# A change to a kernel

A Trainium2 kernel in Tile for eight cores. Each change is traced through the code before it is run; then its result is given, and at the end why.

## The inputs

From the reference program:

~~~python
kernel_name = 'mk_metaformer_d2_conv_nhwc128_02ee6d'
~~~

The reference program's inputs, by name, type and shape, before any split over the cores:

~~~text
x: bfloat16 [1, 256, 256, 128]
L0_conv_ln_scale: bfloat16 [128]
L0_conv_ln_bias: bfloat16 [128]
L0_conv_Wq: bfloat16 [128, 128]
L0_conv_Wk: bfloat16 [128, 128]
L0_conv_Wv: bfloat16 [128, 128]
L0_conv_Wb: bfloat16 [128, 4]
L0_conv_Wg: bfloat16 [128, 128]
L0_conv_Wo: bfloat16 [128, 128]
L0_ffn_W: bfloat16 [128, 128]
L0_ffn_V: bfloat16 [128, 128]
L0_ffn_gamma: bfloat16 [128]
L0_ffn_beta: bfloat16 [128]
L1_conv_ln_w: bfloat16 [128]
L1_conv_ln_b: bfloat16 [128]
L1_conv_W1: bfloat16 [256, 256]
L1_conv_b1: bfloat16 [256]
L1_conv_W2: bfloat16 [64, 64]
L1_conv_b2: bfloat16 [64]
L1_conv_W3: bfloat16 [4, 4]
L1_conv_b3: bfloat16 [4]
L1_conv_We: bfloat16 [128, 128]
L1_conv_be: bfloat16 [128]
L1_ffn_router_w: bfloat16 [128, 8]
L1_ffn_router_b: bfloat16 [8]
L1_ffn_expert_w: bfloat16 [8, 128, 128]
L1_ffn_expert_b: bfloat16 [8, 128]
~~~

## The kernel

This version passes the check below.

~~~python
from contextlib import ExitStack
from concourse import mybir
import concourse.bass as bass
from concourse.replica_groups import get_cc_xor_peer_info
import numpy as np
F32 = mybir.dt.float32
F16 = mybir.dt.float16
BF = mybir.dt.bfloat16
I32 = mybir.dt.int32
AF = mybir.ActivationFunctionType
OP = mybir.AluOpType
AX = mybir.AxisListType
GRP = [list(range(8))]
FTHR = 0.0
VMAX = 3900.0
CS = 15.8
KW = 8
CL = 16
NCH = 512
NCHS = 512
def input_shard_spec():
    return {"x": (None, ("core_a", "core_b", "hbm"), None, None)}
def _consts():
    g = np.arange(256)
    ah, aw = g // 16, g % 16
    r2 = np.zeros((64, 256), np.float32)
    r2[(ah // 2) * 8 + aw // 2, g] = 1
    k2 = (ah % 2) * 2 + aw % 2
    m2 = (k2[:, None] == k2[None, :]).astype(np.float32)
    r3 = np.zeros((4, 256), np.float32)
    r3[(ah // 8) * 2 + aw // 8, g] = 1
    k3 = (ah % 8) * 8 + aw % 8
    m3 = (k3[:, None] == k3[None, :]).astype(np.float32)
    sel = np.zeros((8, 16), np.float32)
    for r in range(8):
        if r > 0:
            sel[r, r - 1] = 1
            sel[r, 8] = 1
    return r2, m2, r3, m3, sel
class Ker:
    def __init__(self, tc, ins, outs, flag):
        self.tc, self.nc, self.ins, self.out, self.flag = tc, tc.nc, ins, outs[0], flag
        r2n, m2n, r3n, m3n, seln = _consts()
        it = self.nc.inline_tensor
        self.consts = [it(a, name=n) for a, n in ((r2n, "c_r2"), (m2n, "c_m2"), (r3n, "c_r3"), (m3n, "c_m3"), (seln, "c_sel"))]
    def rsqrt(self, pool, v, n, tag):
        nc = self.nc
        yi = pool.tile([128, n], I32, name=tag + "yi")
        nc.vector.tensor_scalar(out=yi[:], in0=v.bitcast(I32), scalar1=1, scalar2=None, op0=OP.logical_shift_right)
        nc.vector.tensor_scalar(out=yi[:], in0=yi[:], scalar1=-1, scalar2=0x5F3759DF, op0=OP.mult, op1=OP.add)
        y = yi[:].bitcast(F32)
        t = pool.tile([128, n], F32, name=tag + "t")
        r = pool.tile([128, n], F32, name=tag + "r")
        for it in range(2):
            nc.vector.tensor_tensor(out=t[:], in0=y, in1=y, op=OP.mult)
            nc.vector.tensor_tensor(out=t[:], in0=t[:], in1=v, op=OP.mult)
            nc.vector.tensor_scalar(out=t[:], in0=t[:], scalar1=-0.5, scalar2=1.5, op0=OP.mult, op1=OP.add)
            nc.vector.tensor_tensor(out=r[:], in0=t[:], in1=y, op=OP.mult)
            y = r[:]
        return r
    def ln_stats(self, pool, src, n, mul, eps, tag):
        nc = self.nc
        st = pool.tile([128, n, 6], F32, name=tag + "st")
        for t in range(n):
            nc.vector.bn_stats(out=st[:, t, :], in_=src[t])
        mean = pool.tile([128, n], F32, name=tag + "mean")
        var = pool.tile([128, n], F32, name=tag + "var")
        d = pool.tile([128, n], F32, name=tag + "d")
        nb = pool.tile([128, n], F32, name=tag + "nb")
        nc.gpsimd.tensor_tensor(out=mean[:], in0=st[:, :, 1], in1=st[:, :, 4], op=OP.add)
        nc.gpsimd.tensor_tensor(out=d[:], in0=st[:, :, 1], in1=st[:, :, 4], op=OP.subtract)
        nc.vector.tensor_tensor(out=var[:], in0=st[:, :, 2], in1=st[:, :, 5], op=OP.add)
        nc.gpsimd.tensor_tensor(out=d[:], in0=d[:], in1=d[:], op=OP.mult)
        nc.vector.tensor_scalar(out=var[:], in0=var[:], scalar1=mul / 128.0, scalar2=eps, op0=OP.mult, op1=OP.add)
        nc.vector.tensor_scalar(out=d[:], in0=d[:], scalar1=0.25 * mul, scalar2=None, op0=OP.mult)
        nc.vector.tensor_tensor(out=var[:], in0=var[:], in1=d[:], op=OP.add)
        nc.gpsimd.tensor_scalar(out=mean[:], in0=mean[:], scalar1=0.5, scalar2=None, op0=OP.mult)
        r = self.rsqrt(pool, var[:], n, tag)
        nc.vector.tensor_tensor(out=nb[:], in0=mean[:], in1=r[:], op=OP.mult)
        nc.vector.tensor_scalar(out=nb[:], in0=nb[:], scalar1=-1.0, scalar2=None, op0=OP.mult)
        return mean, r, nb
    def norm(self, eng, out, in_, mean, r, nb, t):
        nc = self.nc
        if eng in "vp":
            (nc.vector if eng == "v" else nc.gpsimd).tensor_scalar(out=out, in0=in_, scalar1=mean[:, t : t + 1], scalar2=r[:, t : t + 1], op0=OP.subtract, op1=OP.mult)
        else:
            nc.scalar.activation(out=out, in_=in_, func=AF.Identity, scale=r[:, t : t + 1], bias=nb[:, t : t + 1])
    def evac(self, k, out, in_):
        if k % 2 == 0:
            self.nc.vector.tensor_copy(out=out, in_=in_)
        else:
            self.nc.scalar.activation(out=out, in_=in_, func=AF.Copy)
    def run(self, safe):
        tc, nc, ins = self.tc, self.nc, self.ins
        mm = nc.tensor.matmul
        V, S, P = nc.vector, nc.scalar, nc.gpsimd
        d_r2, d_m2, d_r3, d_m3, d_sel = self.consts
        sfx = "_safe" if safe else ""
        pid = nc.sync.partition_id()
        with tc.sbuf_pool(name="cst" + sfx, bufs=1) as cp, tc.sbuf_pool(name="wk" + sfx, bufs=2) as wk, tc.sbuf_pool(name="big" + sfx, bufs=1) as bg:
            stk = ExitStack()
            pp = stk.enter_context(tc.psum_pool(name="ps" + sfx, bufs=2))
            psM = lambda dt=F32, n=512: pp.tile([128, n], dt, name="o", tag="o")
            psO = psM
            psT = lambda dt=F16, n=1024: pp.tile([128, n], dt, name="m", tag="m", bufs=1)
            psG = lambda: pp.tile([128, 512], F32, name="gr", tag="gram", bufs=1)
            psS = lambda: pp.tile([128, 1024], F32, name="s", tag="s")
            x = bg.tile([128, 32, 2, 128], BF, name="x", tag="X")
            xd = ins["x"][0].rearrange("i (p e) c -> p i e c", e=2)
            for g in range(4):
                nc.sync.dma_start(out=x[:, g * 8 : g * 8 + 8], in_=xd[:, g * 8 : g * 8 + 8])
            def load(nm, shape, view=None):
                t = cp.tile(shape, BF, name="ld_" + nm)
                nc.scalar.dma_start(out=t[:], in_=view if view is not None else ins[nm][:, :])
                return t
            def col(nm, n=128):
                t = cp.tile([n, 1], BF, name="ldc_" + nm)
                nc.scalar.dma_start(out=t[:], in_=ins[nm][:].rearrange("(c o) -> c o", o=1))
                f = cp.tile([n, 1], F32, name="ldf_" + nm)
                P.tensor_copy(out=f[:], in_=t[:])
                return t, f
            Wq, Wk, Wv, Wg, Wo = (load("L0_conv_" + n, [128, 128]) for n in ("Wq", "Wk", "Wv", "Wg", "Wo"))
            Wb = load("L0_conv_Wb", [128, 4])
            _, ls = col("L0_conv_ln_scale")
            lb, _ = col("L0_conv_ln_bias")
            Wf = load("L0_ffn_W", [128, 128])
            Vf = load("L0_ffn_V", [128, 128])
            _, gam = col("L0_ffn_gamma")
            _, bet = col("L0_ffn_beta")
            idf = cp.tile([128, 128], F32, name="idf")
            P.memset(idf[:], 1.0)
            P.affine_select(out=idf[:], in_=idf[:], pattern=[[-1, 128]], compare_op=OP.is_equal, fill=0.0, base=0, channel_multiplier=1)
            idh = cp.tile([128, 128], F16, name="idh")
            idb = cp.tile([128, 128], BF, name="idb")
            V.tensor_copy(out=idh[:], in_=idf[:])
            V.tensor_copy(out=idb[:], in_=idf[:])
            ones32 = cp.tile([128, 32], BF, name="ones32")
            P.memset(ones32[:], 2.0**-41)
            ncs = cp.tile([128, 1], F32, name="ncs")
            P.memset(ncs[:], -CS)
            oneh = cp.tile([128, 128], F16, name="oneh")
            P.memset(oneh[:], 1.0)
            onef = cp.tile([128, 1], F32, name="onef")
            P.memset(onef[:], 1.0)
            sc = 1.0 / 32**0.5
            wq, wk_, wg = (cp.tile([128, 128], F16, name="h" + n) for n in ("wq", "wk", "wg"))
            wvb = cp.tile([128, 132], F16, name="hwvb")
            wv, wb = wvb[:, 0:128], wvb[:, 128:132]
            V.tensor_scalar(out=wq[:], in0=Wq[:], scalar1=ls[:], scalar2=sc, op0=OP.mult, op1=OP.mult)
            for a, b_ in ((wk_[:], Wk), (wv, Wv), (wg[:], Wg), (wb, Wb)):
                V.tensor_scalar(out=a, in0=b_[:], scalar1=ls[:], scalar2=None, op0=OP.mult)
            wo = cp.tile([128, 128], BF, name="hwo")
            V.tensor_scalar(out=wo[:], in0=Wo[:], scalar1=2.0**-41, scalar2=None, op0=OP.mult)
            pq = psM()
            mm(pq[:, 0:1], lhsT=Wq[:], rhs=lb[:], start=True, stop=True)
            mm(pq[:, 1:2], lhsT=Wg[:], rhs=lb[:], start=True, stop=True)
            qb = cp.tile([128, 1], F32, name="qb")
            gb = cp.tile([128, 1], F32, name="gb")
            V.tensor_scalar(out=qb[:], in0=pq[:, 0:1], scalar1=sc, scalar2=None, op0=OP.mult)
            V.tensor_copy(out=gb[:], in_=pq[:, 1:2])
            mm(pq[:, 2:3], lhsT=Wv[:], rhs=lb[:], start=True, stop=True)
            vbc = cp.tile([128, 1], F32, name="vbc")
            V.tensor_copy(out=vbc[:], in_=pq[:, 2:3])
            wov = cp.tile([128, 128], F16, name="hwov")
            V.tensor_scalar(out=wov[:], in0=Wo[:], scalar1=vbc[:], scalar2=None, op0=OP.mult)
            znT = bg.tile([128, 64, 128], F16, name="znT", tag="A")
            qT = bg.tile([128, 32, 256], F16, name="qT", tag="B")
            kT = bg.tile([128, 32, 256], F16, name="kT", tag="C")
            tg = bg.tile([128, 32, 256], F16, name="tg", tag="E")
            vt = bg.tile([128, 64, 128], F16, name="vt", tag="D")
            bsend = bg.tile([128, 4, 2, 32], F16, name="bsend")
            for g in range(4):
                zn = wk.tile([128, 16, 128], F16, name="zn", tag="lnA")
                src = [x[:, g * 8 + t // 2, t % 2, :] for t in range(16)]
                mean, r, nb = self.ln_stats(wk, src, 16, 1 + 1e-5, 1e-11, "ln")
                for t in range(16):
                    self.norm("v" if t % 2 else "a", zn[:, t, :], src[t], mean, r, nb, t)
                for h in range(2):
                    pt = psM(F16, 1024)
                    for t in range(8):
                        nc.tensor.transpose(pt[:, t * 128 : t * 128 + 128], zn[:, h * 8 + t, :], idh[:])
                    t0 = g * 16 + h * 8
                    self.evac(h, znT[:, t0 : t0 + 8, :], pt[:].rearrange("p (t c) -> p t c", t=8))
                for h in range(4):
                    t0 = g * 16 + h * 4
                    pt = psS()
                    for t in range(4):
                        c0 = (t // 2) * 512 + (t % 2) * 132
                        mm(pt[:, c0 : c0 + 132], lhsT=znT[:, t0 + t, :], rhs=wvb[:], start=True, stop=True)
                    pt4 = pt[:].rearrange("p (a f) -> p a f", a=2)[:, :, 0:264].rearrange("p a (b c) -> p a b c", b=2)
                    self.evac(h, vt[:, t0 : t0 + 4, :].rearrange("p (a b) c -> p a b c", a=2), pt4[:, :, :, 0:128])
                    self.evac(h + 1, bsend[:].rearrange("p h e i -> p i e h")[:, t0 // 2 : t0 // 2 + 2], pt4[:, :, :, 128:132])
            brecv = wk.tile([128, 8, 256], F16, name="brecv", tag="srecv", bufs=1)
            with tc.collective(replica_groups=GRP, shared_outs=[brecv[:]], sems=1) as cc:
                inc = cc.remote_dma_broadcast_einops(brecv[:], bsend[:].rearrange("p h e i -> p (h e i)"), remote_sem=cc.sems[0], repeat="R p f -> S p R f")
                cc.wait_inc(cc.sems[0], inc, acquire=[brecv[:]])
            bT = bg.tile([128, 4, 2, 256], F16, name="bT", tag="bT")
            for h in range(4):
                for ej in range(2):
                    V.tensor_copy(
                        out=bT[:, h, :, ej * 128 : ej * 128 + 128].rearrange("p e (R m) -> p R e m", R=8),
                        in_=brecv[:].rearrange("p R (h e m f) -> p R h e m f", h=4, e=2, m=16)[:, :, h, :, :, ej],
                    )
            znf = znT[:].rearrange("p t c -> p (t c)")
            gsigs = []
            for n in range(16):
                c0 = slice(n * 512, n * 512 + 512)
                pt = psS()
                mm(pt[:, 0:512], lhsT=wq[:], rhs=znf[:, c0], start=True, stop=True)
                mm(pt[:, 512:1024], lhsT=wk_[:], rhs=znf[:, c0], start=True, stop=True)
                V.tensor_scalar(out=qT[:].rearrange("p i j -> p (i j)")[:, c0], in0=pt[:, 0:512], scalar1=qb[:], scalar2=None, op0=OP.add)
                self.evac(n, kT[:].rearrange("p i j -> p (i j)")[:, c0], pt[:, 512:1024])
                pg = psM()
                mm(pg[:], lhsT=wg[:], rhs=znf[:, c0], start=True, stop=True)
                gsig = S.activation(out=tg[:].rearrange("p i j -> p (i j)")[:, c0], in_=pg[:], func=AF.Sigmoid, bias=gb[:])
                gsigs.append(gsig)
            x1 = bg.tile([128, 64, 128], F16, name="x1", tag="F")
            xt = bg.tile([128, CL, NCH + 1], F16, name="xt", tag="G")
            gram = psG()
            nosync = mybir.DependencyInfo(mybir.DependencyClass.NoSync, mybir.DependencyReason.DATA)
            pl_ = S.preload_act_table_set("natural_log_exp_and_others")
            for sg in gsigs:
                tc.add_manual_dep(pl_.ins, sg.ins.name, nosync, reason="table order")
            pes, pos = {}, {}
            acc = cp.tile([128, 64], F32, name="acc")
            def scores(i, hp):
                ps = psS()
                for h2 in range(2):
                    mm(ps[:, h2 * 512 : h2 * 512 + 512], lhsT=idh[:], rhs=bT[:, hp * 2 + h2].rearrange("p e j -> p (e j)"), start=True, stop=True)
                for kt in range(2):
                    for h2 in range(2):
                        h = hp * 2 + h2
                        c0 = h2 * 512 + kt * 256
                        mm(ps[:, c0 : c0 + 256], lhsT=kT[32 * h : 32 * h + 32, i, kt * 128 : kt * 128 + 128], rhs=qT[32 * h : 32 * h + 32, i, :], start=False, stop=True, skip_group_check=True)
                pe = pes[i, hp] = wk.tile([128, 2, 2, 256], BF, name="pe", tag="pe", bufs=4)
                ex = S.activation(out=pe[:].rearrange("p a b c -> p (a b c)"), in_=ps[:], func=AF.Exp, bias=ncs[:], accum_out=acc[:, i * 2 + hp : i * 2 + hp + 1])
                tc.add_manual_dep(ex.ins, pl_.ins.name, nosync, reason="table order")
            def values(i):
                pe = [pes.pop((i, 0)), pes.pop((i, 1))]
                po = pos[i] = psO()
                for kt in range(2):
                    for h in range(4):
                        mm(po[32 * h : 32 * h + 32, 0:256], lhsT=vt[:, i * 2 + kt, 32 * h : 32 * h + 32], rhs=pe[h // 2][:, h % 2, kt, :], start=(kt == 0), stop=(kt == 1), skip_group_check=True)
                for kt in range(2):
                    for h in range(4):
                        mm(po[32 * h : 32 * h + 32, 256:512], lhsT=ones32[:], rhs=pe[h // 2][:, h % 2, kt, :], start=(kt == 0), stop=(kt == 1), skip_group_check=True)
            def finish_row(i):
                po = pos.pop(i)
                a = wk.tile([128, 256], F32, name="att")
                V.tensor_scalar(out=a[:], in0=po[:, 256:512], scalar1=2.0**63, scalar2=2.0**-63, op0=OP.min, op1=OP.max)
                S.activation(out=a[:], in_=a[:], func=AF.Ln)
                S.activation(out=a[:], in_=a[:], func=AF.Exp, scale=-1.0)
                V.tensor_tensor(out=a[:], in0=po[:, 0:256], in1=a[:], op=OP.mult)
                o = wk.tile([128, 256], BF, name="oT")
                P.tensor_tensor(out=o[:], in0=tg[:, i, :], in1=a[:], op=OP.mult)
                return po, o
            def project(i, po, o):
                for e in range(2):
                    ce = slice(e * 128, e * 128 + 128)
                    mm(po[:, ce], lhsT=tg[:, i, ce], rhs=wov[:], start=True, stop=False)
                    mm(po[:, ce], lhsT=o[:, ce], rhs=wo[:], start=False, stop=True)
                V.tensor_tensor(out=x1[:, i * 2 : i * 2 + 2, :], in0=po[:, 0:256].rearrange("p (e c) -> p e c", e=2), in1=x[:, i], op=OP.add)
            def ln2(i0):
                st = wk.tile([128, 8, 6], F32, name="l2st")
                for t in range(8):
                    V.bn_stats(out=st[:, t, :], in_=x1[:, i0 * 2 + t, :])
                mean, var, d = (wk.tile([128, 8], F32, name="l2" + n_) for n_ in ("mean", "var", "d"))
                P.tensor_tensor(out=mean[:], in0=st[:, :, 1], in1=st[:, :, 4], op=OP.add)
                P.tensor_tensor(out=d[:], in0=st[:, :, 1], in1=st[:, :, 4], op=OP.subtract)
                P.tensor_tensor(out=var[:], in0=st[:, :, 2], in1=st[:, :, 5], op=OP.add)
                P.tensor_tensor(out=d[:], in0=d[:], in1=d[:], op=OP.mult)
                P.tensor_scalar(out=mean[:], in0=mean[:], scalar1=0.5, scalar2=None, op0=OP.mult)
                P.tensor_scalar(out=d[:], in0=d[:], scalar1=32.0, scalar2=128.0 * 1e-5, op0=OP.mult, op1=OP.add)
                P.tensor_tensor(out=var[:], in0=var[:], in1=d[:], op=OP.add)
                S.activation(out=var[:], in_=var[:], func=AF.Ln, scale=1.0 / 128)
                S.activation(out=var[:], in_=var[:], func=AF.Exp, scale=-0.5)
                xn = wk.tile([128, 8, 129], F16, name="xn", tag="xn", bufs=2)
                P.memset(xn[:, :, 128:129], 1.0)
                for t in range(8):
                    eng = V if t % 2 else P
                    eng.tensor_scalar(out=xn[:, t, 0:128], in0=x1[:, i0 * 2 + t, :], scalar1=mean[:, t : t + 1], scalar2=var[:, t : t + 1], op0=OP.subtract, op1=OP.mult)
                return xn
            def tr2(i0, xn):
                pt = psT()
                for t in range(8):
                    tt = i0 * 2 + t
                    nc.tensor.transpose(pt[:, t * 128 : t * 128 + 128], xn[:, t, 0:128], idh[:])
                    mm(gram[:, 0:129], lhsT=xn[:, t, 0:128], rhs=xn[:, t, :], start=(tt == 0), stop=(tt == 63), skip_group_check=True)
                for k in range(4):
                    ii = i0 + k
                    V.tensor_copy(
                        out=xt[:, :, 1 + ii * 16 : 17 + ii * 16].rearrange("p (m e) q -> p e q m", e=2),
                        in_=pt[:, k * 256 : k * 256 + 256].rearrange("p (e q m) -> p e q m", e=2, q=16),
                    )
            wof = cp.tile([128, 128], F16, name="hwof") if safe else None
            if safe:
                V.tensor_copy(out=wof[:], in_=Wo[:])
            def safe_row(i):
                po = psO()
                for jt in range(2):
                    cj = slice(jt * 128, jt * 128 + 128)
                    for h in range(4):
                        ps = psS()
                        for kt in range(2):
                            mm(ps[:, kt * 128 : kt * 128 + 128], lhsT=bT[:, h, kt, cj], rhs=idh[:], start=True, stop=True)
                        mm(ps[:, 512:768], lhsT=qT[32 * h : 32 * h + 32, i, cj], rhs=kT[32 * h : 32 * h + 32, i, :], start=True, stop=True)
                        sb = wk.tile([128, 256], F32, name="att")
                        V.tensor_copy(out=sb[:], in_=ps[:, 0:256])
                        V.tensor_tensor(out=sb[:], in0=sb[:], in1=ps[:, 512:768], op=OP.add)
                        m = wk.tile([128, 1], F32, name="smax")
                        V.tensor_reduce(out=m[:], in_=sb[:], axis=AX.X, op=OP.max)
                        V.tensor_scalar(out=sb[:], in0=sb[:], scalar1=m[:], scalar2=None, op0=OP.subtract)
                        S.activation(out=sb[:], in_=sb[:], func=AF.Exp)
                        V.tensor_reduce(out=m[:], in_=sb[:], axis=AX.X, op=OP.add)
                        V.reciprocal(out=m[:], in_=m[:])
                        pn = wk.tile([128, 256], F16, name="oT")
                        V.tensor_scalar(out=pn[:], in0=sb[:], scalar1=m[:], scalar2=None, op0=OP.mult)
                        pt = psT()
                        for kt in range(2):
                            nc.tensor.transpose(pt[:, kt * 128 : kt * 128 + 128], pn[:, kt * 128 : kt * 128 + 128], idh[:])
                        pe = wk.tile([128, 2, 128], F16, name="pe", tag="pe", bufs=4)
                        V.tensor_copy(out=pe[:].rearrange("p a c -> p (a c)"), in_=pt[:, 0:256])
                        for kt in range(2):
                            mm(po[32 * h : 32 * h + 32, cj], lhsT=vt[:, i * 2 + kt, 32 * h : 32 * h + 32], rhs=pe[:, kt, :], start=(kt == 0), stop=(kt == 1), skip_group_check=True)
                o = wk.tile([128, 256], F16, name="oT")
                V.tensor_tensor(out=o[:], in0=po[:, 0:256], in1=tg[:, i, :], op=OP.mult)
                px = psO()
                for e in range(2):
                    ce = slice(e * 128, e * 128 + 128)
                    mm(px[:, ce], lhsT=tg[:, i, ce], rhs=wov[:], start=True, stop=False)
                    mm(px[:, ce], lhsT=o[:, ce], rhs=wof[:], start=False, stop=True)
                V.tensor_tensor(out=x1[:, i * 2 : i * 2 + 2, :], in0=px[:, 0:256].rearrange("p (e c) -> p e c", e=2), in1=x[:, i], op=OP.add)
            if safe:
                for i in range(32):
                    safe_row(i)
                    if i % 4 == 3:
                        tr2(i - 3, ln2(i - 3))
            fin, lns = {}, {}
            for u in range(0 if safe else 64 + 16):
                i, kt = u // 2, u % 2
                if i < 32:
                    scores(i, kt)
                if kt == 1 and 1 <= i < 33:
                    values(i - 1)
                if kt == 1 and 0 <= i - 1 < 32:
                    fin[i - 1] = finish_row(i - 1)
                if kt == 0 and 0 <= i - 3 < 32:
                    project(i - 3, *fin.pop(i - 3))
                    if (i - 3) % 4 == 3:
                        lns[i - 6] = ln2(i - 6)
                if kt == 1 and (i - 8) in lns:
                    tr2(i - 8, lns.pop(i - 8))
            assert not lns and not fin
            NS = 129 + KW // 2
            ssend = wk.tile([128, NS], F32, name="ssend", bufs=1)
            V.tensor_copy(out=ssend[:, 0:129], in_=gram[:, 0:129])
            V.tensor_copy(out=ssend[:, 129:NS].bitcast(F16), in_=xt[:, CL - KW : CL, NCH])
            srecv = wk.tile([128, 8, NS], F32, name="srecv", tag="srecv", bufs=1)
            with tc.collective(replica_groups=GRP, shared_outs=[srecv[:]], sems=1) as cc:
                inc = cc.remote_dma_broadcast_einops(srecv[:], ssend[:], remote_sem=cc.sems[0], repeat="R p f -> S p R f")
                cc.wait_inc(cc.sems[0], inc, acquire=[srecv[:]])
            sel = cp.tile([128, 16], F32, name="sel")
            nc.sync.dma_start(out=sel[:], in_=d_sel[bass.ds(pid, 1), :].broadcast_to([128, 16]))
            hm = wk.tile([128, KW, 8], F32, name="hm")
            V.tensor_tensor(out=hm[:], in0=srecv[:, :, 129:NS].bitcast(F16).rearrange("p r k -> p k r"), in1=sel[:, 0:8].rearrange("p (o r) -> p o r", o=1).broadcast_to([128, KW, 8]), op=OP.mult)
            with nc.allow_low_precision(reason="one-hot pick"):
                V.tensor_reduce(out=xt[:, CL - KW : CL, 0], in_=hm[:], axis=AX.X, op=OP.add)
            gs = wk.tile([128, 129], F32, name="gs", bufs=1)
            V.tensor_reduce(out=gs[:], in_=srecv[:, :, 0:129].rearrange("p r f -> p f r"), axis=AX.X, op=OP.add)
            V.tensor_scalar(out=gs[:], in0=gs[:], scalar1=1.0 / 65536, scalar2=None, op0=OP.mult)
            good = cp.tile([128, 2], F32, name="good")
            if not safe:
                fz = wk.tile([128, 129], F32, name="fz", bufs=1)
                V.tensor_scalar(out=fz[:], in0=gs[:], scalar1=0.0, scalar2=0.0, op0=OP.mult, op1=OP.is_equal)
                V.tensor_reduce(out=good[:, 0:1], in_=fz[:], axis=AX.X, op=OP.min)
            WfT = cp.tile([128, 128], F32, name="WfT")
            pw = psM(BF, 1024)
            nc.tensor.transpose(pw[:, 0:128], Wf[:], idb[:])
            nc.tensor.transpose(pw[:, 128:256], Vf[:], idb[:])
            V.tensor_copy(out=WfT[:], in_=pw[:, 0:128])
            VT = cp.tile([128, 128], BF, name="VT")
            V.tensor_copy(out=VT[:], in_=pw[:, 128:256])
            p1 = psM()
            mm(p1[:, 0:128], lhsT=gs[:, 0:128], rhs=WfT[:], start=True, stop=True)
            mm(p1[:, 128:129], lhsT=WfT[:], rhs=gs[:, 128:129], start=True, stop=True)
            pr = wk.tile([128, 128], F32, name="pr")
            V.tensor_tensor(out=pr[:], in0=p1[:, 0:128], in1=WfT[:], op=OP.mult)
            mw = wk.tile([128, 1], F32, name="mw")
            V.tensor_copy(out=mw[:], in_=p1[:, 128:129])
            p2 = psM()
            mm(p2[:, 0:1], lhsT=pr[:], rhs=onef[:], start=True, stop=True)
            vv = wk.tile([128, 1], F32, name="vv")
            V.tensor_tensor(out=vv[:], in0=mw[:], in1=mw[:], op=OP.mult)
            V.tensor_tensor(out=vv[:], in0=p2[:, 0:1], in1=vv[:], op=OP.subtract)
            V.tensor_scalar(out=vv[:], in0=vv[:], scalar1=0.0, scalar2=1e-5, op0=OP.max, op1=OP.add)
            ra = self.rsqrt(wk, vv[:], 1, "bn")
            av = wk.tile([128, 1], F32, name="av")
            V.tensor_tensor(out=av[:], in0=ra[:], in1=gam[:], op=OP.mult)
            bb = wk.tile([128, 1], F32, name="bb")
            V.tensor_tensor(out=bb[:], in0=av[:], in1=mw[:], op=OP.mult)
            V.tensor_tensor(out=bb[:], in0=bet[:], in1=bb[:], op=OP.subtract)
            ws = wk.tile([128, 128], F16, name="ws")
            V.tensor_scalar(out=ws[:], in0=Wf[:], scalar1=av[:], scalar2=None, op0=OP.mult)
            pw2 = psM(F16, 1024)
            nc.tensor.transpose(pw2[:, 0:128], ws[:], idh[:])
            wsT = wk.tile([128, 128], F16, name="wsT")
            V.tensor_copy(out=wsT[:], in_=pw2[:, 0:128])
            ys = bg.tile([128, NCH, CL], F16, name="ys", tag="A")
            if not safe:
                yw = [wk.tile([128, NCH], F16, name=f"yw{q}", bufs=1) for q in range(2)]
                V.memset(yw[0][:], 0.5)
                for t in range(-KW, CL):
                    for gr in range(2):
                        c0 = gr * 256
                        pz = psS()
                        off = 1 if t >= 0 else 0
                        mm(pz[:, 0:256], lhsT=wsT[:], rhs=xt[:, t % CL, off + c0 : off + c0 + 256], start=True, stop=False)
                        k = t + KW
                        prev = yw[k % 2][:, c0 : c0 + 256] if t <= 0 else ys[:, c0 : c0 + 256, t - 1]
                        mm(pz[:, 0:256], lhsT=VT[:], rhs=prev, start=False, stop=True)
                        dst = yw[(k + 1) % 2][:, c0 : c0 + 256] if t < 0 else ys[:, c0 : c0 + 256, t]
                        S.activation(out=dst, in_=pz[:, 0:256], func=AF.Sigmoid, bias=bb[:])
                        if t == -1 and gr == 0:
                            V.tensor_tensor(out=yw[(k + 1) % 2][:, 0:1], in0=yw[(k + 1) % 2][:, 0:1], in1=sel[:, 8:9], op=OP.mult)
            else:
                yb = wk.tile([128, CL], F16, name="yb", bufs=1)
                V.memset(yb[:], 0.0)
                for rnd in range(8):
                    with tc.For_i(0, NCHS, 1) as ci:
                        for t in range(CL):
                            pz = psS()
                            mm(pz[:, 0:1], lhsT=wsT[:], rhs=xt[:, t, bass.ds(ci + 1, 1)], start=True, stop=False)
                            mm(pz[:, 0:1], lhsT=VT[:], rhs=yb[:, (t - 1) % CL : (t - 1) % CL + 1], start=False, stop=True)
                            S.activation(out=yb[:, t : t + 1], in_=pz[:, 0:1], func=AF.Sigmoid, bias=bb[:])
                        V.tensor_copy(out=ys[:, bass.ds(ci, 1), :].rearrange("p o t -> p (o t)"), in_=yb[:])
                    if rnd < 7:
                        es = wk.tile([128, 1], F32, name="es", bufs=1)
                        er = wk.tile([128, 8], F32, name="er", bufs=1)
                        V.tensor_copy(out=es[:], in_=yb[:, CL - 1 : CL])
                        with tc.collective(replica_groups=GRP, shared_outs=[er[:]], sems=1) as cc:
                            inc = cc.remote_dma_broadcast_einops(er[:], es[:], remote_sem=cc.sems[0], repeat="R p f -> S p (R f)")
                            cc.wait_inc(cc.sems[0], inc, acquire=[er[:]])
                        ec = wk.tile([128, 8], F32, name="ec", bufs=1)
                        V.tensor_tensor(out=ec[:], in0=er[:], in1=sel[:, 0:8], op=OP.mult)
                        V.tensor_reduce(out=es[:], in_=ec[:], axis=AX.X, op=OP.add)
                        V.tensor_copy(out=yb[:, CL - 1 : CL], in_=es[:])
            stk.close()
            stk = ExitStack()
            pp = stk.enter_context(tc.psum_pool(name="pt" + sfx, bufs=2))
            psY = lambda: pp.tile([128, 512], F32, name="y", tag="y", bufs=4)
            x2 = bg.tile([128, 2, 8, 2, 256], F16, name="x2", tag="E")
            x2t = x2[:].rearrange("p a s b (e c) -> p (a s b e) c", e=2)
            for n in range(8):
                pt = psM(F16, 1024)
                for t in range(8):
                    tt = n * 8 + t
                    i, e = tt // 2, tt % 2
                    nc.tensor.transpose(pt[:, t * 128 : t * 128 + 128], ys[:, i * 16 : i * 16 + 16, :].rearrange("p q m -> p (q m)")[:, e : 256 : 2], idh[:])
                V.tensor_tensor(out=x2t[:, n * 8 : n * 8 + 8, :], in0=pt[:].rearrange("p (t c) -> p t c", t=8), in1=x1[:, n * 8 : n * 8 + 8, :], op=OP.add)
            land2 = nc.dram_tensor("land2" + sfx, [2, 8, 2, 128, 256], F16)
            xg = bg.tile([128, 2, 2, 16, 128], F16, name="xg", tag="A")
            with tc.collective(replica_groups=GRP, shared_outs=[land2[:, :, :, :, :]], sems=2) as cc:
                tot = [0, 0]
                for be in range(2):
                    for al in range(2):
                        tot[be] += cc.remote_dma_broadcast_einops(land2[be, :, al], x2[:, al, :, be, :], remote_sem=cc.sems[be], rearrange="R p S f -> S R p f")
                for be in range(2):
                    cc.wait_inc(cc.sems[be], tot[be], acquire=[land2[be]])
                    for gt in range(2):
                        nc.sync.dma_start(
                            out=xg[:, gt, be].rearrange("p w c -> p (w c)"),
                            in_=land2[be, gt * 4 : gt * 4 + 4].rearrange("r a p f -> (r a p f)").rearrange("(q f) -> q f", q=128),
                        )
            if not safe:
                kb = wk.tile([128, 32], F32, name="kb", bufs=1)
                V.tensor_reduce(out=kb[:], in_=kT[:], axis=AX.X, op=OP.add)
                kblk = wk.tile([128, 4, 288], F16, name="kblk", bufs=1)
                P.memset(kblk[:], 0.0)
                for h in range(4):
                    hs = slice(32 * h, 32 * h + 32)
                    V.tensor_scalar(out=kblk[hs].rearrange("p a (b s) -> p a b s", s=36)[:, :, :, h], in0=kb[hs].rearrange("p (a b) -> p a b", a=4), scalar1=1.0 / 256, scalar2=None, op0=OP.mult)
                bi = wk.tile([128, 4, 128], F16, name="bi", bufs=1)
                P.memset(bi[:], 0.0)
                for h in range(4):
                    P.memset(bi[:, h].rearrange("p (q f) -> p q f", f=4)[:, :, h], 1.0 / 256)
                pj = psG()
                for h in range(4):
                    for kt in range(2):
                        mm(pj[:, 0:256], lhsT=bi[:, h, :], rhs=bT[:, h, kt, :], start=(h + kt == 0), stop=True, skip_group_check=True)
                for a in range(4):
                    for b in range(8):
                        mm(pj[32 * a : 32 * a + 32, 0:256], lhsT=kblk[:, a, b * 32 : b * 32 + 32], rhs=qT[:, a * 8 + b, :], start=False, stop=True, skip_group_check=True)
                ms = wk.tile([128, 2], F32, name="ms", bufs=1)
                mr = wk.tile([128, 16], F32, name="mr", bufs=1)
                V.tensor_reduce(out=ms[:, 0:1], in_=pj[:, 0:256], axis=AX.X, op=OP.min)
                V.tensor_reduce(out=ms[:, 1:2], in_=acc[:], axis=AX.X, op=OP.max)
                V.tensor_scalar(out=ms[:, 0:1], in0=ms[:, 0:1], scalar1=CS - 20.7, scalar2=None, op0=OP.is_ge)
                V.tensor_scalar(out=ms[:, 1:2], in0=ms[:, 1:2], scalar1=2.0**96, scalar2=None, op0=OP.is_le)
                with tc.collective(replica_groups=GRP, shared_outs=[mr[:]], sems=1) as cc:
                    inc = cc.remote_dma_broadcast_einops(mr[:], ms[:], remote_sem=cc.sems[0], repeat="R p f -> S p (R f)")
                    cc.wait_inc(cc.sems[0], inc, acquire=[mr[:]])
                V.tensor_reduce(out=ms[:, 0:1], in_=mr[:], axis=AX.X, op=OP.min)
                V.tensor_tensor(out=good[:, 0:1], in0=good[:, 0:1], in1=ms[:, 0:1], op=OP.mult)
                gv = None
                for k in range(5):
                    pv = psM()
                    mm(pv[:, 0:128], lhsT=(Vf if k == 0 else gv)[:], rhs=(Vf if k == 0 else gv)[:], start=True, stop=True)
                    gv = wk.tile([128, 128], F32, name="gv")
                    V.tensor_copy(out=gv[:], in_=pv[:, 0:128])
                gq = wk.tile([128, 128], F32, name="pr")
                V.tensor_tensor(out=gq[:], in0=gv[:], in1=gv[:], op=OP.mult)
                V.tensor_reduce(out=good[:, 1:2], in_=gq[:], axis=AX.X, op=OP.add)
                pf_ = psM()
                mm(pf_[0:1, 0:2], lhsT=onef[:], rhs=good[:], start=True, stop=True)
                g2 = wk.tile([1, 2], F32, name="g2", bufs=1)
                V.tensor_scalar(out=g2[:, 0:1], in0=pf_[0:1, 0:1], scalar1=127.5, scalar2=None, op0=OP.is_ge)
                V.tensor_scalar(out=g2[:, 1:2], in0=pf_[0:1, 1:2], scalar1=VMAX, scalar2=None, op0=OP.is_le)
                V.tensor_tensor(out=g2[:, 0:1], in0=g2[:, 0:1], in1=g2[:, 1:2], op=OP.mult)
                V.tensor_scalar(out=self.flag[:], in0=g2[:, 0:1], scalar1=0.5, scalar2=FTHR, op0=OP.is_lt, op1=OP.add)
            W1 = [load("L1_conv_W1", [128, 256], None if False else ins["L1_conv_W1"][k * 128 : k * 128 + 128, :]) for k in range(1)]
            W1b = cp.tile([128, 256], BF, name="ld_W1b")
            nc.scalar.dma_start(out=W1b[:], in_=ins["L1_conv_W1"][128:256, :])
            W1 = [W1[0], W1b]
            W2 = load("L1_conv_W2", [64, 64])
            W3 = load("L1_conv_W3", [4, 4])
            We = load("L1_conv_We", [128, 128])
            b1 = cp.tile([128, 2], BF, name="ld_b1")
            nc.scalar.dma_start(out=b1[:], in_=ins["L1_conv_b1"][:].rearrange("(t p) -> p t", p=128), allow_slow_non_contiguous=True)
            b2, _ = col("L1_conv_b2", 64)
            b3, _ = col("L1_conv_b3", 4)
            R2 = cp.tile([64, 256], BF, name="R2")
            P.dma_start(out=R2[:], in_=d_r2[:, :])
            R3 = cp.tile([4, 256], BF, name="R3")
            P.dma_start(out=R3[:], in_=d_r3[:, :])
            mk2 = cp.tile([128, 2, 256], BF, name="mk2")
            P.dma_start(out=mk2[:], in_=d_m2[:, :].rearrange("(t p) g -> p t g", p=128))
            mk3 = cp.tile([128, 2, 256], BF, name="mk3")
            P.dma_start(out=mk3[:], in_=d_m3[:, :].rearrange("(t p) g -> p t g", p=128))
            pa = psM(BF, 1024)
            nc.tensor.transpose(pa[0:64, 0:64], W2[:], idb[0:64, 0:64])
            nc.tensor.transpose(pa[:, 128:256], We[:], idb[:])
            W2T = cp.tile([64, 64], BF, name="W2T")
            V.tensor_copy(out=W2T[:], in_=pa[0:64, 0:64])
            WeT = cp.tile([128, 128], F16, name="WeT")
            V.tensor_copy(out=WeT[:], in_=pa[:, 128:256])
            pu = psM()
            mm(pu[0:64, 0:256], lhsT=W2T[:], rhs=R2[:], start=True, stop=True)
            U2 = cp.tile([64, 256], BF, name="U2")
            V.tensor_copy(out=U2[:], in_=pu[0:64, 0:256])
            pu3 = psM()
            mm(pu3[0:4, 0:256], lhsT=W3[:], rhs=R3[:], start=True, stop=True)
            U3 = cp.tile([4, 256], BF, name="U3")
            V.tensor_copy(out=U3[:], in_=pu3[0:4, 0:256])
            M2 = cp.tile([128, 2, 256], BF, name="M2")
            M3T = cp.tile([128, 2, 256], BF, name="M3T")
            for (R, U, mk, dst) in ((R2, U2, mk2, M2), (R3, U3, mk3, M3T)):
                for t in range(2):
                    pm = psM()
                    mm(pm[:, 0:256], lhsT=R[:, t * 128 : t * 128 + 128], rhs=U[:], start=True, stop=True)
                    V.tensor_tensor(out=dst[:, t, :], in0=pm[:, 0:256], in1=mk[:, t, :], op=OP.mult)
            AT = cp.tile([128, 2, 256], F16, name="AT")
            MT = cp.tile([128, 2, 256], F16, name="MT")
            for (L, Rr, dst) in ((None, M3T, AT), (W1, AT, MT)):
                for t in range(2):
                    pm = psM()
                    for q in range(2):
                        lh = M2[:, q, t * 128 : t * 128 + 128] if L is None else L[q][:, t * 128 : t * 128 + 128]
                        mm(pm[:, 0:256], lhsT=lh, rhs=Rr[:, q, :], start=(q == 0), stop=(q == 1))
                    V.tensor_copy(out=dst[:, t, :], in_=pm[:, 0:256])
            b2e = cp.tile([128, 2], BF, name="b2e")
            pm = psM()
            for t in range(2):
                mm(pm[:, t : t + 1], lhsT=R2[:, t * 128 : t * 128 + 128], rhs=b2[:], start=True, stop=True)
            V.tensor_copy(out=b2e[:], in_=pm[:, 0:2])
            pbc = psM()
            for q in range(2):
                mm(pbc[0:1, 0:256], lhsT=b1[:, q : q + 1], rhs=AT[:, q, :], start=(q == 0), stop=False)
            for q in range(2):
                mm(pbc[0:1, 0:256], lhsT=b2e[:, q : q + 1], rhs=M3T[:, q, :], start=False, stop=False)
            mm(pbc[0:1, 0:256], lhsT=b3[:], rhs=R3[:], start=False, stop=True)
            bc = cp.tile([1, 256], F16, name="bc")
            V.tensor_copy(out=bc[:], in_=pbc[0:1, 0:256])
            pse = psM()
            mm(pse[0:1, 0:128], lhsT=oneh[:, 0:1], rhs=WeT[:], start=True, stop=True)
            sWe = cp.tile([1, 128], F16, name="sWe")
            V.tensor_copy(out=sWe[:], in_=pse[0:1, 0:128])
            beR = cp.tile([33, 128], BF, name="beR")
            cbL = cp.tile([128, 2, 128], F16, name="cbL")
            cbR = cp.tile([128, 2, 128], F16, name="cbR")
            P.memset(cbL[:], 0.0)
            P.memset(cbR[:], 0.0)
            P.memset(cbL[32:33], 1.0)
            P.tensor_copy(out=cbL[0:1].rearrange("p t c -> p (t c)"), in_=bc[:])
            nc.scalar.dma_start(out=beR[32:33, :], in_=ins["L1_conv_be"][:].rearrange("(o c) -> o c", o=1))
            for t in range(2):
                P.tensor_copy(out=cbR[0:1, t, :], in_=sWe[:])
                P.tensor_copy(out=cbR[32:33, t, :], in_=beR[32:33, :])
            def rowb(nm, n=128):
                t = cp.tile([128, n], BF, name="rb_" + nm)
                nc.scalar.dma_start(out=t[:], in_=ins[nm][:].rearrange("(o c) -> o c", o=1).broadcast_to([128, n]))
                return t
            lw = rowb("L1_conv_ln_w")
            lbb = rowb("L1_conv_ln_b")
            u = bg.tile([128, 2, 2, 16, 128], F16, name="u", tag="D")
            x3 = bg.tile([128, 2, 2, 16, 128], F16, name="x3", tag="E")
            def ln3(b, hf):
                w0 = hf * 8
                src = [xg[:, t // 8, b, w0 + t % 8, :] for t in range(16)]
                mean, r, nb = self.ln_stats(wk, src, 16, 1 + 1e-5, 1e-11, "ln")
                h = wk.tile([128, 16, 128], F16, name="h3", tag="lnA")
                for t in range(16):
                    self.norm("v" if t % 2 else ("a" if t % 4 else "p"), h[:, t, :], src[t], mean, r, nb, t)
                V.tensor_tensor(out=h[:], in0=h[:], in1=lw[:].rearrange("p (o c) -> p o c", o=1).broadcast_to([128, 16, 128]), op=OP.mult)
                for g in range(2):
                    P.tensor_tensor(out=h[:, g * 8 : g * 8 + 8], in0=h[:, g * 8 : g * 8 + 8], in1=lbb[:].rearrange("p (o c) -> p o c", o=1).broadcast_to([128, 8, 128]), op=OP.add)
                    S.activation(out=u[:, g, b, w0 : w0 + 8, :], in_=h[:, g * 8 : g * 8 + 8], func=AF.Gelu)
            def mix(b, hf):
                for w2 in range(hf * 4, hf * 4 + 4):
                    pm = psY()
                    for k in range(2):
                        for gt in range(2):
                            mm(pm[:, k * 256 : k * 256 + 256], lhsT=u[:, gt, b, w2 * 2 + k, :], rhs=MT[:, gt, :], start=(gt == 0), stop=(gt == 1))
                    mT = wk.tile([128, 2, 2, 128], F16, name="mT")
                    self.evac(1, mT[:].rearrange("p a b c -> p (a b c)"), pm[:, 0:512])
                    pc = psM()
                    for kt in range(2):
                        mm(pc[:, kt * 256 : kt * 256 + 256], lhsT=cbL[:, kt, :], rhs=cbR[:].rearrange("p t c -> p (t c)"), start=True, stop=True)
                        for k in range(2):
                            c0 = (kt * 2 + k) * 128
                            mm(pc[:, c0 : c0 + 128], lhsT=mT[:, k, kt, :], rhs=WeT[:], start=False, stop=True, skip_group_check=True)
                    V.tensor_tensor(out=x3[:, :, b, w2 * 2 : w2 * 2 + 2, :], in0=pc[:].rearrange("p (a k c) -> p a k c", a=2, k=2), in1=xg[:, :, b, w2 * 2 : w2 * 2 + 2, :], op=OP.add)
            Ew = cp.tile([128, 8, 128], BF, name="Ew")
            nc.scalar.dma_start(out=Ew[:], in_=ins["L1_ffn_expert_w"][:, :, :].rearrange("e d c -> d e c"))
            Eb = cp.tile([128, 128], BF, name="Ebp")
            P.memset(Eb[:], 0.0)
            nc.scalar.dma_start(out=Eb[0:8, :], in_=ins["L1_ffn_expert_b"][:, :])
            gTs = [bg.tile([128, 16, 128], F16, name="gT0", tag="bT"), wk.tile([128, 16, 128], F16, name="gT1", tag="srecv", bufs=1)]
            for q in range(2):
                P.memset(gTs[q][:], 0.0)
            Rw = load("L1_ffn_router_w", [128, 8])
            rb = rowb("L1_ffn_router_b", 8)
            rbt = cp.tile([128, 8], F32, name="rbt")
            P.iota(rbt[:].bitcast(I32), pattern=[[1, 8]], base=0, channel_multiplier=0)
            rbi = cp.tile([128, 8], F32, name="rbi")
            V.tensor_scalar(out=rbi[:], in0=rbt[:].bitcast(I32), scalar1=-1e-6, scalar2=None, op0=OP.mult)
            V.tensor_tensor(out=rbi[:], in0=rbi[:], in1=rb[:], op=OP.add)
            ot = bg.tile([128, 2, 2, 16, 128], BF, name="ot", tag="X")
            ov = self.out[0].rearrange("(k a s b) (aw u f) c -> k b a aw s u (f c)", k=2, a=8, s=8, aw=16, u=2)
            def route(b, hf):
                w0 = hf * 8
                src = [x3[:, t // 8, b, w0 + t % 8, :] for t in range(16)]
                mean, r, nb = self.ln_stats(wk, src, 16, 1.0, 1e-5, "ln")
                xn4 = wk.tile([128, 16, 128], F16, name="xn4", tag="lnA")
                xnT = wk.tile([128, 16, 128], F16, name="xnT")
                for t in range(16):
                    self.norm("v" if t % 2 else "a", xn4[:, t, :], src[t], mean, r, nb, t)
                for q in range(2):
                    pt = psM(F16, 1024)
                    for t in range(8):
                        nc.tensor.transpose(pt[:, t * 128 : t * 128 + 128], xn4[:, q * 8 + t, :], idh[:])
                    self.evac(q, xnT[:, q * 8 : q * 8 + 8, :], pt[:].rearrange("p (t c) -> p t c", t=8))
                pl = psM()
                for t in range(16):
                    mm(pl[:, t * 8 : t * 8 + 8], lhsT=xnT[:, t, :], rhs=Rw[:], start=True, stop=True)
                L = wk.tile([128, 16, 8], F32, name="L")
                D = wk.tile([128, 16, 8], F32, name="D")
                m1 = wk.tile([128, 16], F32, name="m1")
                g1 = wk.tile([128, 16], F32, name="g1")
                bc8 = lambda a_: a_[:].rearrange("p (t o) -> p t o", o=1).broadcast_to([128, 16, 8])
                V.tensor_tensor(out=L[:], in0=pl[:, 0:128].rearrange("p (t e) -> p t e", e=8), in1=rbi[:].rearrange("p (o e) -> p o e", o=1).broadcast_to([128, 16, 8]), op=OP.add)
                V.tensor_reduce(out=m1[:], in_=L[:], axis=AX.X, op=OP.max)
                V.tensor_tensor(out=D[:], in0=L[:], in1=bc8(m1), op=OP.subtract)
                V.tensor_scalar(out=L[:], in0=D[:], scalar1=0.0, scalar2=-1e30, op0=OP.is_ge, op1=OP.mult)
                V.tensor_tensor(out=L[:], in0=L[:], in1=D[:], op=OP.add)
                V.tensor_reduce(out=m1[:], in_=L[:], axis=AX.X, op=OP.max)
                S.activation(out=g1[:], in_=m1[:], func=AF.Tanh, scale=-0.5)
                V.tensor_tensor(out=L[:], in0=L[:], in1=bc8(m1), op=OP.is_ge)
                V.tensor_scalar(out=m1[:], in0=g1[:], scalar1=-0.5, scalar2=0.5, op0=OP.mult, op1=OP.add)
                V.tensor_scalar(out=g1[:], in0=g1[:], scalar1=0.5, scalar2=0.5, op0=OP.mult, op1=OP.add)
                gt_ = wk.tile([128, 16, 8], F32, name="gates")
                V.scalar_tensor_tensor(out=gt_[:], in0=D[:], scalar=0.0, in1=bc8(g1), op0=OP.is_ge, op1=OP.mult)
                V.tensor_tensor(out=L[:], in0=L[:], in1=bc8(m1), op=OP.mult)
                V.tensor_tensor(out=gt_[:], in0=gt_[:], in1=L[:], op=OP.add)
                gh = wk.tile([128, 16, 8], F16, name="gh")
                V.tensor_copy(out=gh[:], in_=gt_[:])
                gT = gTs[hf]
                for q in range(2):
                    pg = psM(F16, 1024)
                    for t in range(8):
                        nc.tensor.transpose(pg[0:8, t * 128 : t * 128 + 128], gh[:, q * 8 + t, :], idh[:])
                    self.evac(q, gT[0:8, q * 8 : q * 8 + 8, :], pg[0:8, :].rearrange("p (t c) -> p t c", t=8))
                return xnT, gt_, gh, gT
            def experts(t4s, b, hf, xnT, gt_, gh, gT):
                w0 = hf * 8
                for t4 in t4s:
                    pf = psT(F32, 512) if t4 % 2 == 0 else psG()
                    for t1 in range(4):
                        t = t4 * 4 + t1
                        yg = wk.tile([128, 8, 128], F16, name="yg", tag="pe", bufs=4)
                        py = [psY(), psY()]
                        for hh in (1, 0):
                            mm(py[hh][:], lhsT=xnT[:, t, :], rhs=Ew[:, hh * 4 : hh * 4 + 4, :].rearrange("p e c -> p (e c)"), start=True, stop=True)
                        bcg = lambda g_, e0, e1: g_[:, t, e0:e1].rearrange("p (e o) -> p e o", o=1).broadcast_to([128, e1 - e0, 128])
                        S.activation(out=yg[:, 6:8, :].rearrange("p e c -> p (e c)"), in_=py[1][:, 256:512], func=AF.Copy)
                        P.tensor_tensor(out=yg[:, 6:8, :], in0=yg[:, 6:8, :], in1=bcg(gh, 6, 8), op=OP.mult)
                        for e in range(4, 6):
                            S.activation(out=yg[:, e, :], in_=py[1][:, (e - 4) * 128 : (e - 3) * 128], func=AF.Copy, scale=gt_[:, t, e : e + 1])
                        V.tensor_tensor(out=yg[:, 0:4, :], in0=py[0][:].rearrange("p (e c) -> p e c", e=4), in1=bcg(gt_, 0, 4), op=OP.mult)
                        fo = pf[:, t1 * 128 : t1 * 128 + 128]
                        for e in range(8):
                            mm(fo, lhsT=idh[:], rhs=yg[:, e, :], start=(e == 0), stop=False)
                        mm(fo, lhsT=gT[:, t, :], rhs=Eb[:], start=False, stop=True)
                    kt = t4 // 2
                    wq_ = w0 + (t4 % 2) * 4
                    V.tensor_tensor(out=ot[:, kt, b, wq_ : wq_ + 4, :], in0=pf[:].rearrange("p (t c) -> p t c", t=4), in1=x3[:, kt, b, wq_ : wq_ + 4, :], op=OP.add)
            def send(st, pieces):
                rvs, srcs = [], []
                for b, hf, kt in pieces:
                    rvs.append(bg.tile([128, 8, 1024], BF, name="rv", tag="CBFGADCB"[(b * 2 + hf) * 2 + kt]))
                    srcs.append(ot[:, kt, b, hf * 8 : hf * 8 + 8].rearrange("p w c -> p (w c)"))
                with tc.collective(replica_groups=GRP, shared_outs=[r_[:] for r_ in rvs], sems=len(rvs), stream=f"g{st}") as cc:
                    for arm in tc.SwitchCoreId([mybir.EngineType.Pool, mybir.EngineType.SP], n=128):
                        me = arm.logical % 8
                        if me:
                            to = get_cc_xor_peer_info(arm.logical, me)
                            for rv, src, sem in zip(rvs, srcs, cc.sems):
                                cc.remote_dma(rv[:, me, :], src, remote_sem=sem, pid=to.peer_pid, routing_id=to.peer_routing_id, dma_engine_mask=to.peer_dma_mask)
                        else:
                            cc.wait_entry_barrier(synchronizes=[r_[:] for r_ in rvs])
                            inc = sum(get_cc_xor_peer_info(arm.logical + r, r).peer_dma_mask.bit_count() for r in range(1, 8))
                            for rv, src in zip(rvs, srcs):
                                nc.sync.dma_start(out=rv[:, 0, :], in_=src)
                            for (b, hf, kt), rv, sem in zip(pieces, rvs, cc.sems):
                                cc.wait_inc(sem, inc, acquire=[rv[:]])
                                for a8 in range(8):
                                    nc.sync.dma_start(out=ov[kt, b, a8, :, :, hf], in_=rv[a8 * 16 : a8 * 16 + 16])
            ph = [(b, hf) for b in range(2) for hf in range(2)]
            rt = {}
            both = lambda g: [(*ph[g], 0), (*ph[g], 1)]
            sends = [both(0), both(1), both(2), both(3)[:1], both(3)[1:]]
            for step in ("l0", "l1", "m0", "r0", "l2", "m1", "r1", "e00", "e01", "e02", "e03", "l3", "m2", "r2", "e10", "e11", "s0", "e12", "e13", "m3", "r3", "e20", "e21", "s1", "e22", "e23", "e30", "s2", "e31", "e32", "s3", "e33", "s4"):
                g = int(step[1])
                if step[0] == "l":
                    ln3(*ph[g])
                elif step[0] == "m":
                    mix(*ph[g])
                elif step[0] == "r":
                    rt[g] = route(*ph[g])
                elif step[0] == "s":
                    send(g, sends[g])
                else:
                    experts([int(step[2])], *ph[g], *rt[g])
            stk.close()
def kernel(tc, ins, outs):
    nc = tc.nc
    with tc.sbuf_pool(name="flg", bufs=1) as fp:
        flag = fp.tile([1, 1], I32, name="flag")
        k = Ker(tc, ins, outs, flag)
        k.run(False)
        bad = nc.values_load(flag[0:1, 0:1], min_val=0, max_val=1)
        with tc.If(bad > 0):
            k.run(True)
~~~

## The check

Each version is built for the chip and then run in the instruction-level simulator with its race detector on. The run must end, and the outputs must be finite and agree with the reference within bounds. A version can fail by a data race, a semaphore race, a deadlock, NaN or inf, wrong values, a read of memory that it has not written, or a refusal by the build. The simulator fills memory that was never written with NaN and refuses most reads of bytes that still belong to an earlier tile. Tile gives a tile its slot at its first write; tiles of one tag take their slots in the order in which the code first writes them, while other ready work may be reordered; a deadlock over slots is found when the kernel is built.

## Change 1, to the kernel above

~~~diff
--- before.py
+++ after.py
@@ -719,7 +719,9 @@
                     rvs.append(bg.tile([128, 8, 1024], BF, name="rv", tag="CBFGADCB"[(b * 2 + hf) * 2 + kt]))
                     srcs.append(ot[:, kt, b, hf * 8 : hf * 8 + 8].rearrange("p w c -> p (w c)"))
                 with tc.collective(replica_groups=GRP, shared_outs=[r_[:] for r_ in rvs], sems=len(rvs), stream=f"g{st}") as cc:
-                    for arm in tc.SwitchCoreId([mybir.EngineType.Pool, mybir.EngineType.SP], n=128):
+                    for rv, src in zip(rvs, srcs):
+                        nc.sync.dma_start(out=rv[:, 0, :], in_=src)
+                    for arm in tc.SwitchCoreId([mybir.EngineType.Pool], n=128):
                         me = arm.logical % 8
                         if me:
                             to = get_cc_xor_peer_info(arm.logical, me)
@@ -728,12 +730,13 @@
                         else:
                             cc.wait_entry_barrier(synchronizes=[r_[:] for r_ in rvs])
                             inc = sum(get_cc_xor_peer_info(arm.logical + r, r).peer_dma_mask.bit_count() for r in range(1, 8))
-                            for rv, src in zip(rvs, srcs):
-                                nc.sync.dma_start(out=rv[:, 0, :], in_=src)
-                            for (b, hf, kt), rv, sem in zip(pieces, rvs, cc.sems):
+                            for rv, sem in zip(rvs, cc.sems):
                                 cc.wait_inc(sem, inc, acquire=[rv[:]])
-                                for a8 in range(8):
-                                    nc.sync.dma_start(out=ov[kt, b, a8, :, :, hf], in_=rv[a8 * 16 : a8 * 16 + 16])
+                for arm in tc.SwitchCoreId([mybir.EngineType.SP], n=128):
+                    if arm.logical % 8 == 0:
+                        for (b, hf, kt), rv in zip(pieces, rvs):
+                            for a8 in range(8):
+                                nc.sync.dma_start(out=ov[kt, b, a8, :, :, hf], in_=rv[a8 * 16 : a8 * 16 + 16])
             ph = [(b, hf) for b in range(2) for hf in range(2)]
             rt = {}
             both = lambda g: [(*ph[g], 0), (*ph[g], 1)]
~~~

### Trace

1. The diff, in order.
 - Hunk 1a adds, inside `tc.collective` and before any switch, `nc.sync.dma_start(out=rv[:, 0, :], in_=src)` for each piece. It runs on every core and touches `rv` (tags C, B, F, G, A, D, C, B) and `ot`.
 - Hunk 1b narrows `tc.SwitchCoreId([Pool, SP], n=128)` to `[Pool]`.
 - Hunk 2a removes the local copy from the `me == 0` arm, where it stood after `cc.wait_entry_barrier`.
 - Hunk 2b shortens the receiver's loop to `cc.wait_inc(sem, inc, acquire=[rv[:]])`.
 - Hunk 2c adds, after the collective closes, `tc.SwitchCoreId([SP], n=128)` with the eight output DMAs per piece where `arm.logical % 8 == 0`.

2. Shapes of the moved copy. `rv` is [128, 8, 1024] BF, so `rv[:, 0, :]` is [128, 1024]. The source is `ot[:, kt, b, hf*8 : hf*8+8]`, [128, 8, 128] flattened to [128, 1024] BF. Dtype and count match, so there is no cast, and SP may issue a plain copy. Both ends are in SBUF. The operands are the same as before the move.

3. Which bytes are written by whom? On core 0 the local copy fills index 0. Peer `me` runs `cc.remote_dma(rv[:, me, :], src, ...)` to `arm.logical` xor `me`, so core 1 fills index 1, core 4 index 4 and core 7 index 7. Indices 0 to 7 are then all written, each by one writer, and the read `rv[a8*16 : a8*16+16]` for a8 = 0..7 covers 128 partitions. No byte of the output read lacks a writer. On cores 1 to 7 index 0 is now written too and is never read there; no peer sends into those cores, so those bytes meet no remote write.

4. Can the local copy, now ahead of `wait_entry_barrier`, collide with a remote write on core 0? Its bytes are index 0 (2,048 bytes per partition from the start of the tile), and the remote writes begin at index 1. An early arrival from core 1 therefore overlaps nothing of the copy, whichever lands first. For these two DMA writes a race needs shared bytes, and here there are none.

5. Can the local copy strike the previous tenant of the slot? It is the first printed write of the new `rv`, and Tile orders a slot's new tile after the release of the old one, which depends on all its accessors.
 - s0 takes C and B, last held by `kT` and `qT`. Their last readers are the `kb` reduction and the `pj` matmuls, long before.
 - s1 takes F (`x1`) and G (`xt`), last read by the `x2` adds and the recurrence.
 - s2 takes A (`xg`) and D (`u`). Both are last read in `m3`, which stands before "s2" in the step list.
 - s3 takes C again and s4 takes B again, after s0's tiles.
The slot order is the same as before, since the sends, each with the first writes of its tiles, stand in the same order in the step list.

6. What about remote writes into a reused slot? For s3 core 0 must not declare C free until s0's output DMAs have read it. Those reads now come from an SP block outside s0's collective. They are still written before s3 in the code and are accessors of s0's tile, so the release of that tile waits for them. The lines inside `tc.collective` that send the readiness are not printed. What is printed is that `shared_outs` names the new tile, whose slot becomes free only by that release.

7. The order wait, then read. Before, `cc.wait_inc` and the output DMAs stood in one arm. Now the wait is in a Pool block and the reads are in a later SP block. What carries the order? `acquire=[rv[:]]` names the whole tile, so the wait counts as an access that the later SP read must follow, and Tile generates that semaphore across engines. The same form is used for `brecv`: `cc.wait_inc(cc.sems[0], inc, acquire=[brecv[:]])`, then reads on Vector after the collective has closed. The tool's own dependency tracking closes this.

8. Does the acquired tile hide the local copy from the reader? Index 0 is written by an SP DMA, and the Trainium skill's DMA page warns that issuing from the same queue does not order two DMAs; a completion semaphore is needed. The output DMAs are on the same SP queue, so queue order gives nothing. The tracked chain does: the DMA writes `rv[:, 0, :]`, and `wait_entry_barrier(synchronizes=...)` and `wait_inc(acquire=[rv[:]])` touch the whole tile, so the Pool block waits for the DMA's completion and the SP read waits for Pool. The order holds directly or through Pool.

9. Semaphore counts. `inc` still sums seven `dma_engine_mask` bit counts, and the senders still use the same `peer_dma_mask`. The zip now pairs `rvs` with `cc.sems` without `pieces`. With two pieces that is sems[0] with rvs[0] and sems[1] with rvs[1]; with one piece (s3, s4) it is one pair. The sender's zip has the same order. The local copy adds nothing to `cc.sems`. No wait can be met by a different increment, each piece having its own semaphore.

10. Does any instruction now lie outside a switch's engine list? In the Pool arms only `remote_dma`, `wait_entry_barrier` and `wait_inc` remain, and both `nc.sync` calls have left. Which engine the three `cc` calls occupy is not printed. The list gave SP for the `nc.sync` DMAs, and Pool for the rest is consistent with it. If a `cc` call needed SP, the build would refuse; no printed line shows that.

11. Can it hang? On core 0 the Pool queue blocks in `wait_inc` of s0 until seven peers have sent. Each peer's send needs its own `ot` and core 0's readiness for that collective, which precedes the blocked wait. At s1 the peers need core 0's readiness for F and G, whose old readers are done. At s3 they need core 0's SP output DMAs of s0, which follow a wait already met by s0's sends. At s4 the same holds for B. Core 0's Pool then resumes with `P.tensor_tensor` on `yg`. SP blocked in an output block delays the later local copies and output DMAs behind it, and the sends it waits for need none of those. The chain has no cycle.

12. Remaining names. In the SP block `pieces`, `rvs` and `ov` are in scope, and `b, hf, kt` are unpacked there. Seven of eight arms are empty; they issue no output DMA. `ov[kt, b, a8, :, :, hf]` and its source are the lines as they were, so the layout of the output is unchanged.

13. Weighing. No certain fault was found on any schedule. The riskiest new access is the SP copy into `rv[:, 0, :]` ahead of the entry barrier; it is closed by bytes disjoint from `rv[:, me, :]` and, towards the reader, by `acquire=[rv[:]]`. What is left is the unprinted collective builder, which might object to a shared output touched before its barrier, or might place readiness differently. The forecast is a pass, with a build refusal next and a data race after that.

Verdict before the run: it passes the check (chance of passing: 66 in 100).

### Result

The version passed the check.

## Why change 1 passed

A near version read memory that it had not written, or went out of bounds:

~~~text
concourse.bass_interp.WorkerFailure: Worker process crashed during simulation: 2 (exit code 1), 3 (exit code 1), 4 (exit code 1), 5 (exit code 1), 6 (exit code 1), 7 (exit code 1), 8 (exit code 1)
Worker 2 raised RuntimeError: Attempt to read data for sbuf tensor rv_4611 (id: 452) accessed memory that's potentially conflicting with
- kT_189 (line 168, id: 42)
(The other workers' errors are in this exception's `raised`, and on stderr.)
~~~

From that version to this one:

~~~diff
--- before.py
+++ after.py
@@ -733,7 +733,9 @@
                             for rv, sem in zip(rvs, cc.sems):
                                 cc.wait_inc(sem, inc, acquire=[rv[:]])
-                for (b, hf, kt), rv in zip(pieces, rvs):
-                    for a8 in range(8):
-                        nc.sync.dma_start(out=ov[kt, b, a8, :, :, hf], in_=rv[a8 * 16 : a8 * 16 + 16])
+                for arm in tc.SwitchCoreId([mybir.EngineType.SP], n=128):
+                    if arm.logical % 8 == 0:
+                        for (b, hf, kt), rv in zip(pieces, rvs):
+                            for a8 in range(8):
+                                nc.sync.dma_start(out=ov[kt, b, a8, :, :, hf], in_=rv[a8 * 16 : a8 * 16 + 16])
             ph = [(b, hf) for b in range(2) for hf in range(2)]
             rt = {}
~~~

The weakest place is who reads `rv` after the join. The senders' arms aim `cc.remote_dma(rv[:, me, :], ...)` at `arm.logical` xor `me`, so only the core with `arm.logical % 8 == 0` receives indices 1 to 7. On the other seven cores the moved copy writes `rv[:, 0, :]` and nothing fills the rest of the slot. For s0's first piece that slot has tag C, earlier held by `kT`.

The near version ran the output DMAs on every core. Its message fits: workers 2 to 8 crash, worker 1 is absent (likely the receiver, counting from 1), and a read of `rv_4611` meets bytes of `kT_189`. The one difference is the guard `if arm.logical % 8 == 0:` inside `tc.SwitchCoreId([mybir.EngineType.SP], n=128)`, which leaves those reads to the core whose eight indices all have a writer.

On that core the order also survives the move. `cc.wait_inc` with `acquire=[rv[:]]` executes nothing here; it makes later reads of `rv` wait for the count, and a reader after the join waits for the largest total over the arms, which is `inc`. The early local copy shares no bytes with indices 1 to 7. The deciding rule, that bytes of an earlier tile may not be read, comes from the check and the message. On a chip: not run.

The trace in hindsight. Step 3 decided it, with step 12: only the receiver has writers for all eight indices, and the other arms are empty.

Step 11 is false in "On core 0 the Pool queue blocks in `wait_inc` of s0": by default that call executes nothing and holds no engine. Step 7's "Now the wait is in a Pool block" is true of where the call stands in the code; the later reads of `rv` wait themselves. Step 8's "Pool block waits for the DMA's completion" fails for `wait_inc`; the copy-to-read order holds by its direct route. In step 13 the copy is also ordered before the read by Tile's tracking of the write to `rv[:, 0, :]`.

Steps 6 and 10 rested on unprinted builder lines. The pass settles step 10's refusal and, in the simulator, the copy ahead of `wait_entry_barrier`. No step asked what cores 1 to 7 would read without the guard.

To carry over. When reads of a landing buffer move out of a per-core arm, check for each core which slices have a writer, and that the read keeps the receiver's guard; then check that its order comes from the acquired buffer, not from an engine standing in the wait.
